# A change to a kernel

A Trainium2 kernel in raw Bass. Each change is traced through the code before it is run; then its result is given, and at the end why.

## The inputs

The reference program's inputs, by name, type and shape:

~~~text
L0_attn_x: float32 [1, 2048, 128]
L0_attn_W_in: float32 [128, 288]
L0_attn_w_conv: float32 [4, 1, 288]
L0_attn_b_conv: float32 [288]
L0_attn_theta: float32 [1, 1, 32, 4, 4]
L0_attn_decay_slopes: float32 [28]
L0_attn_anchor_slopes: float32 [4]
L0_attn_score_scale: float32 [32]
L0_attn_deriv_logits: float32 [3]
L0_attn_norm_scale: float32 [32]
L0_attn_W_re: float32 [16, 4]
L0_attn_W_im: float32 [16, 4]
L0_attn_W_out: float32 [128, 128]
L0_ffn_router_w: float32 [64, 128]
L0_ffn_correction_bias: float32 [64]
L0_ffn_up_w: float32 [64, 128, 64]
L0_ffn_down_w: float32 [64, 64, 128]
L0_ffn_shared_up_w: float32 [128, 256]
L0_ffn_shared_down_w: float32 [256, 128]
L0_c: float32 [1, 128]
L0_wmod: float32 [128, 768]
L1_attn_Wqa: float32 [128, 64]
L1_attn_Wqb: float32 [64, 128]
L1_attn_Wkva: float32 [128, 32]
L1_attn_Wkvb: float32 [32, 64]
L1_attn_Wout: float32 [128, 128]
L1_attn_bout: float32 [128]
L1_ffn_w_router: float32 [128, 8]
L1_ffn_w_gating: float32 [128, 8]
L1_ffn_w_gate: float32 [8, 128, 512]
L1_ffn_w_up: float32 [8, 128, 512]
L1_ffn_w_down: float32 [8, 512, 128]
L1_c: float32 [1, 128]
L1_wmod: float32 [128, 768]
~~~

## The kernel

This version passes the check below. Parts that the changes do not touch are left out, as marked.

~~~python
from contextlib import ExitStack
import concourse.bass as bass
from concourse import mybir
F32 = mybir.dt.float32
BF16 = mybir.dt.bfloat16
ALU = mybir.AluOpType
ACT = mybir.ActivationFunctionType
AX_X = mybir.AxisListType.X
P = 128
T = 2048
D = 128
NT = T // P
CW = 512
NC = T // CW
TPC = CW // P
K0, H0, M0 = 32, 4, 4
TAPS = 4
E0, I0, ISH = 64, 64, 256
NG0, GE0, TOPG, TOPK = 8, 8, 4, 8
GP = 4
NPAIR = E0 // 2
NLOAD = NPAIR // GP
NSH = ISH // P
H1, G1, HD = 16, 4, 8
QL, KVL = 64, 32
HPG = H1 // G1
NSPLIT = 3
KROWS = NSPLIT * NSPLIT * HD
E1, F1 = 8, 512
FT = F1 // P
PI = 3.1415925
HALF_PI = 1.5707963267948966
INV_2PI = 0.15915494309189535
TWO_PI_HI = 6.28125
TWO_PI_LO = 0.0019353071795864769
ROUND = 12582912.0
BIG = 1.0e30
EPS = 1e-5
def p1_units():
    return [(t, u) for t in range(NT) for u in range(t // TPC + 1)]
def p2_steps():
    return [(c, j) for c in range(NC) for j in range(TPC * c + TPC)]
def adaln_two_layers(nc, A, out):
    ctx = ExitStack()
    with ctx:
        def sb(name, shape, dt=F32):
            return ctx.enter_context(nc.sbuf_tensor(name, shape, dt))
        def sem(name):
            return ctx.enter_context(nc.semaphore(name))
        xt = sb("xt", [P, NT, D])
        xn = sb("xn", [P, NT, D])
        PAD = TAPS - 1
        hT = sb("hT", [P, PAD + T])
        wslot = sb("wslot", [P, 2, 1536])
        ident = sb("ident", [P, P])
        identb = sb("identb", [P, P], BF16)
        maskqk = sb("maskqk", [P, P], BF16)
        maskkq = sb("maskkq", [P, P], BF16)
        blk = sb("blk", [P, P])
        stats = sb("stats", [P, NT, 6])
        mv = sb("mv", [P, NT, 2])
        sd = sb("sd", [P, NT])
        rstd = sb("rstd", [P, NT])
        modc = sb("modc", [P, 2, 8])
        gar = sb("gar", [P, 2, D])
        wo0 = sb("wo0", [P, D])
        wo1 = sb("wo1", [P, D])
        bo1 = sb("bo1", [P, D])
        wqa = sb("wqa", [P, QL])
        wkva = sb("wkva", [P, KVL])
        wqb = sb("wqb", [QL, 2, D])
        wkvb = sb("wkvb", [KVL, G1 * HD * 2])
        wkk = sb("wkk", [KVL, 3, G1 * HD])
        wr1 = sb("wr1", [P, 2 * E1])
        rwn = sb("rwn", [E0, D])
        rwT = sb("rwT", [P, E0])
        cbias = sb("cbias", [P, E0])
        tri = sb("tri", [P, NG0, NG0])
        tiny = sb("tiny", [P, 64])
        AW = 40000
        arena = sb("arena", [P, AW])
        ps = ctx.enter_context(nc.psum_tensor("ps", [P, 8, CW], F32))
        at = [0]
        def take(shape, dt=F32, parts=P):
            n = 1
            for s in shape:
                n *= s
            words = n if dt == F32 else (n + 1) // 2
            v = arena[0:parts, at[0]:at[0] + words]
            at[0] += words
            assert at[0] <= AW, at[0]
            if dt != F32:
                v = v.bitcast(dt)
            if len(shape) > 1:
                names = "abcd"[:len(shape)]
                v = v.rearrange("p (" + " ".join(names) + ") -> p " + " ".join(names),
                                **{names[i]: shape[i] for i in range(1, len(shape))})
            return v
        wmod = take([2, 6 * D])
        scb = take([2, P])
        win = take([2 * D + K0])
        wcv = take([TAPS, 2 * D + K0])
        wfold = take([TAPS, 3, P])
        wrows = take([2, M0, H0])
        bd = take([2, M0, K0, H0])
        tw = take([T])
        pw = take([T])
        gate = take([T])
        yg = xn[:, :, :].rearrange("p n d -> p (n d)")
        den = take([T])
        xv = take([2, CW])
        phi = take([2, M0, CW])
        ang = take([2, M0, CW])
        nums = take([2, 2 * M0, CW])
        sqs = take([2 * M0, CW])
        pw_poly = take([2, CW])
        tmp = take([3, CW])
        ssq = take([CW])
        fac = take([2, CW])
        at[0] = 0
        scores = take([NT, E0])
        sfc = take([NT, E0])
        msk = take([NT, E0])
        b1 = take([NT, E0])
        b2 = take([NT, E0])
        comb3 = take([NT, 3, E0], BF16)
        combT = take([T], BF16)
        combL = take([T], BF16)
        sel = take([NPAIR, P], BF16)
        gsm = take([10, NT * NG0])
        top8 = take([NT, 8])
        wsum = take([3, NT])
        wsh = take([2, ISH])
        relu = take([2, CW])
        gsq = take([2, CW])
        hid = take([2, CW])
        yT = take([T])
        assert at[0] <= AW
        at[0] = 0
        qst = take([H1, T], BF16)
        kst = take([G1, T], BF16)
        vaug = take([NT, G1, 32])
        ropec = take([T])
        ropes = take([T])
        rope_at = at[0]
        latq = take([2, CW])
        latk = take([2, CW])
        ra = take([2, CW])
        rb = take([2, CW])
        rk = take([2, CW])
        rl = take([2, CW])
        q3 = take([2, NSPLIT, CW], BF16)
        k3 = take([2, NSPLIT, CW], BF16)
        probs = arena[:, rope_at:rope_at + 2 * HPG * CW].rearrange("p (a b c) -> p a b c", a=2, b=HPG)
        mx = take([HPG, NT, NC])
        nmx = take([HPG * NT])
        nres = take([HPG * NT])
        nm2 = take([2, HPG * NT], BF16)
        nrow = take([P], BF16)
        oT = take([CW])
        rden = take([TPC, HPG])
        otok = xn
        oTT = take([2, CW])
        at[0] = 0
        hcw = take([E1, T])
        silg = take([2, CW])
        hid1 = take([2, CW])
        lg = take([NT, 2 * E1])
        ex = take([NT, 2 * E1])
        cw = take([NT, E1])
        sm = take([6, NT * 2])
        y1T = take([T])
        obuf = take([NT, D])
        qs_dram = nc.dram_tensor("q_parts", [NSPLIT, P, T], BF16).ap()
        ks_dram = nc.dram_tensor("k_parts", [NSPLIT, G1 * HD, T], BF16).ap()
        ld_x = [sem(f"ld_x{c}") for c in range(NC)]
        ld_mod = sem("ld_mod")
        ld_a = sem("ld_a")
        ld_const = sem("ld_const")
        ld_small = sem("ld_small")
        ld_b = sem("ld_b")
        ld_c = sem("ld_c")
        ld_sel = sem("ld_sel")
        ld_rope = sem("ld_rope")
        ld_w0 = [sem(f"ld_w0_{i}") for i in range(2)]
        ld_w1 = [sem(f"ld_w1_{i}") for i in range(2)]
        st_qk = [sem(f"st_qk{b}") for b in range(2)]
        ld_kst = sem("ld_kst")
        ld_qst = [sem(f"ld_qst{g}") for g in range(G1)]
        ld_nm = [sem(f"ld_nm{g}") for g in range(G1)]
        st_out = sem("st_out")
        s_v = sem("s_v")
        s_a = sem("s_a")
        pad_zero = sem("pad_zero")
        silu_c = sem("silu_c")
        scb_ready = sem("scb_ready")
        mod_mm = sem("mod_mm")
        mod_ready = sem("mod_ready")
        slope_in = sem("slope_in")
        slope_e = sem("slope_e")
        slope_u = sem("slope_u")
        slope_l = sem("slope_l")
        slope_ready = sem("slope_ready")
        fold_ready = sem("fold_ready")
        tw_ready = sem("tw_ready")
        dl_max = sem("dl_max")
        dl_exp = sem("dl_exp")
        bd_ready = sem("bd_ready")
        wo_ready = sem("wo_ready")
        N_LN = 4
        ln_var = [sem(f"ln_var{i}") for i in range(N_LN)]
        ln_sd = [sem(f"ln_sd{i}") for i in range(N_LN)]
        ln_xn = [sem(f"ln_xn{i}") for i in range(N_LN)]
        ln_tr = [sem(f"ln_tr{i}") for i in range(N_LN)]
        ln_h = [sem(f"ln_h{i}") for i in range(N_LN)]
        zs_mm = sem("zs_mm")
        zs_lin = sem("zs_lin")
        zs_exp = sem("zs_exp")
        pw_ready = sem("pw_ready")
        zv_mm = sem("zv_mm")
        zg_mm = sem("zg_mm")
        xv_ready = sem("xv_ready")
        gate_ready = sem("gate_ready")
        phi_ready = sem("phi_ready")
        trig_ready = sem("trig_ready")
        num_ready = sem("num_ready")
        sq_ready = sem("sq_ready")
        y_mm = sem("y_mm")
        ss_mm = sem("ss_mm")
        q_ready = sem("q_ready")
        rt_ready = sem("rt_ready")
        yg_ready = sem("yg_ready")
        o0_mm = sem("o0_mm")
        x1_ready = sem("x1_ready")
        rw_tr = sem("rw_tr")
        rw_ready = sem("rw_ready")
        lg_mm = sem("lg_mm")
        sig_ready = sem("sig_ready")
        sh_up = sem("sh_up")
        sh_hid = sem("sh_hid")
        sh_down = sem("sh_down")
        comb_ready = sem("comb_ready")
        comb_tr = sem("comb_tr")
        comb_T = sem("comb_T")
        moe_up = sem("moe_up")
        moe_cb = sem("moe_cb")
        moe_relu = sem("moe_relu")
        moe_g = sem("moe_g")
        moe_hid = sem("moe_hid")
        moe_down = sem("moe_down")
        y0_ready = sem("y0_ready")
        y0_tr = sem("y0_tr")
        x2_ready = sem("x2_ready")
        wk_ready = sem("wk_ready")
        kones = sem("kones")
        vzero = sem("vzero")
        mxinit = sem("mxinit")
        lat_mm = sem("lat_mm")
        lat_ready = sem("lat_ready")
        qk_mm = sem("qk_mm")
        v_mm = sem("v_mm")
        v_ready = sem("v_ready")
        rope_done = sem("rope_done")
        split_ready = sem("split_ready")
        x2b_ready = sem("x2b_ready")
        p1_mm = sem("p1_mm")
        p1_max = sem("p1_max")
        nm_ready = sem("nm_ready")
        nm_tr = sem("nm_tr")
        nm_row = sem("nm_row")
        p2_mm = sem("p2_mm")
        p2_exp = sem("p2_exp")
        pv_mm = sem("pv_mm")
        o_copy = sem("o_copy")
        o_tr = sem("o_tr")
        o_norm = sem("o_norm")
        ot_tr = sem("ot_tr")
        ot_ready = sem("ot_ready")
        o1_mm = sem("o1_mm")
        x3_ready = sem("x3_ready")
        lg1_mm = sem("lg1_mm")
        lg1_max = sem("lg1_max")
        lg1_exp = sem("lg1_exp")
        cw_ready = sem("cw_ready")
        cw_tr = sem("cw_tr")
        hcw_ready = sem("hcw_ready")
        ffn_g = sem("ffn_g")
        ffn_u = sem("ffn_u")
        ffn_silu = sem("ffn_silu")
        ffn_hid = sem("ffn_hid")
        ffn_down = sem("ffn_down")
        y1_ready = sem("y1_ready")
        y1_tr = sem("y1_tr")
        out_ready = sem("out_ready")
        UNITS = p1_units()
        STEPS = p2_steps()
        NU, NS = len(UNITS), len(STEPS)
        PER_STEP = 5
        def moe_units(lo, hi):
            return [(k // NC, k % NC) for k in range(lo, hi)]
        MU = 2 * GP * NC
        assert MU == 2 * FT * NC
        N_IT0 = NLOAD // 2
        N_IT1 = E1 // 2
        def up0(slot, pair):
            return wslot[:, slot, pair * P:(pair + 1) * P]
        def down0(slot, pair):
            return wslot[:, slot, GP * P + pair * P:GP * P + (pair + 1) * P]
        def w1(slot, which, ft):
            return wslot[:, slot, which * F1 + ft * P:which * F1 + (ft + 1) * P]
        def tiles(c):
            return range(TPC * c, TPC * c + TPC)
        def chunk(c):
            return slice(c * CW, (c + 1) * CW)
        def bank_of(step_bank, w0, w1_):
            return ps[:, step_bank, w0:w1_]
        col = {n: i for i, n in enumerate(
            "c0 c1 sc0 sc1 bval bgate bs ssb ss slope nabs esl usl dsl msl rsl lsl zsl sp nsd".split())}
        def tc(name, n=1, parts=P):
            return tiny[0:parts, col[name]:col[name] + n]
# ... lines 321 to 333 left out
        def _(sp):
# ... lines 335 to 352 left out
            def by_head(dst, lo, n, src):
                sp.dma_start(dst[H0 * lo:H0 * (lo + n), :],
                             src.rearrange("(k h b) -> k h b", h=1, b=1).broadcast_to([n, H0, 1]))\
                  .then_inc(ld_small, 16)
# ... lines 357 to 380 left out
            def load0(slot, n):
                sp.dma_start(wslot[:, slot, 0:GP * P].rearrange("p (e f) -> p e f", f=I0),
                             up_v[:, bass.ds(2 * GP * n, 2 * GP), :]).then_inc(ld_w0[slot], 16)
                sp.dma_start(wslot[:, slot, GP * P:2 * GP * P].rearrange("p (n d) -> p n d", d=D),
                             down_v[:, bass.ds(GP * n, GP), :]).then_inc(ld_w0[slot], 16)
            for slot in range(2):
                load0(slot, slot)
            for dst, name in ((wqa[:, :], "L1_attn_Wqa"), (wkva[:, :], "L1_attn_Wkva"),
                              (wqb[:, 0, :], "L1_attn_Wqb"), (wkvb[:, :], "L1_attn_Wkvb"),
                              (wo1[:, :], "L1_attn_Wout"), (wr1[:, 0:E1], "L1_ffn_w_router"),
                              (wr1[:, E1:2 * E1], "L1_ffn_w_gating"), (identb[:, :], "identb"),
                              (maskqk[:, :], "maskqk"), (maskkq[:, :], "maskkq")):
                sp.dma_start(dst, A[name]).then_inc(ld_c, 16)
            sp.dma_start(bo1[:, :], A["L1_attn_bout"].rearrange("(a n) -> a n", a=1).broadcast_to([P, D]))\
              .then_inc(ld_c, 16)
            sp.wait_ge(x1_ready, NC)
            sp.dma_start(wsh[:, 0, :], A["L0_ffn_shared_up_w"]).then_inc(ld_sel, 16)
            sp.dma_start(wsh[:, 1, :].rearrange("p (n d) -> p n d", d=D),
                         A["L0_ffn_shared_down_w"].rearrange("(n p) d -> p n d", p=P)).then_inc(ld_sel, 16)
            sp.dma_start(sel, A["sel"].rearrange("p (n f) -> p n f", f=P)).then_inc(ld_sel, 16)
            with sp.Fori(1, N_IT0) as it:
                for slot in range(2):
                    sp.wait_ge(moe_down, it * MU + (slot * GP * NC - GP * NC))
                    load0(slot, it * 2 + slot)
            w1_views = [A["L1_ffn_w_gate"], A["L1_ffn_w_up"],
                        A["L1_ffn_w_down"].rearrange("e (n p) d -> e p n d", p=P)]
            def load1(slot, e):
                for which in range(2):
                    sp.dma_start(wslot[:, slot, which * F1:(which + 1) * F1],
                                 w1_views[which][bass.ds(e, 1), :, :].rearrange("a p n -> (a p) n"))\
                      .then_inc(ld_w1[slot], 16)
                sp.dma_start(wslot[:, slot, 2 * F1:3 * F1].rearrange("p (n d) -> p n d", d=D),
                             w1_views[2][bass.ds(e, 1), :, :, :].rearrange("a p n d -> (a p) n d"))\
                  .then_inc(ld_w1[slot], 16)
            sp.wait_ge(x2_ready, NC)
            sp.dma_start(ropec, A["ropec"]).then_inc(ld_rope, 16)
            sp.dma_start(ropes, A["ropes"]).then_inc(ld_rope, 16)
            for slot in range(2):
                load1(slot, slot)
            for c in range(NC):
                sp.wait_ge(split_ready, 2 * c + 2)
                sp.dma_start(qs_dram[:, :, chunk(c)].rearrange("s p t -> p s t"), q3[:, c % 2])\
                  .then_inc(st_qk[c % 2], 16)
                sp.dma_start(ks_dram[:, :, chunk(c)].rearrange("s p t -> p s t"),
                             k3[0:G1 * HD, c % 2]).then_inc(st_qk[c % 2], 16)
            for b in range(2):
                sp.wait_ge(st_qk[b], 16 * NC)
            sp.wait_ge(kones, 1)
            def rows(a, b):
                return slice((a * NSPLIT + b) * HD, (a * NSPLIT + b + 1) * HD)
            for a in range(NSPLIT):
                for b in range(NSPLIT):
                    sp.dma_start(kst[rows(a, b), :, :],
                                 ks_dram[b].rearrange("(g d) t -> d g t", d=HD)).then_inc(ld_kst, 16)
            for g in range(G1):
                for a in range(NSPLIT):
                    for b in range(NSPLIT):
                        sp.dma_start(qst[rows(a, b), HPG * g:HPG * g + HPG, :],
                                     qs_dram[a, HPG * HD * g:HPG * HD * (g + 1), :]
                                     .rearrange("(h d) t -> d h t", d=HD)).then_inc(ld_qst[g], 16)
            for g in range(G1):
                sp.wait_ge(nm_row, g + 1)
                for s in range(2):
                    sp.dma_start(qst[KROWS + s:KROWS + s + 1, HPG * g:HPG * g + HPG, :]
                                 .rearrange("p h t -> p (h t)"),
                                 nrow[s * HPG * NT:(s + 1) * HPG * NT, :]).then_inc(ld_nm[g], 16)
            with sp.Fori(1, N_IT1) as it:
                for slot in range(2):
                    sp.wait_ge(ffn_down, it * MU + (slot * FT * NC - FT * NC))
                    load1(slot, it * 2 + slot)
            out_v = out.rearrange("a (n p) d -> p (a n) d", p=P)
            for c in range(NC):
                sp.wait_ge(out_ready, c + 1)
                sp.dma_start(out_v[:, TPC * c:TPC * c + TPC, :], obuf[:, TPC * c:TPC * c + TPC, :])\
                  .then_inc(st_out, 16)
            sp.wait_ge(st_out, 16 * NC)
        @block.gpsimd
        def _(pool):
            nc.gpsimd.memset(hT[:, 0:PAD], 0.0).then_inc(pad_zero, 1)
            pool.wait_ge(x2_ready, NC)
            nc.gpsimd.memset(kst[64:96, :, :], 1.0).then_inc(kones, 1)
            pool.wait_ge(kones, 1)
            nc.gpsimd.memset(vaug, 0.0).then_inc(vzero, 1)
            pool.wait_ge(vzero, 1)
            nc.gpsimd.memset(vaug[:, :, :, HD:HD + 1], 1.0).then_inc(vzero, 1)
            pool.wait_ge(vzero, 2)
            nc.gpsimd.memset(mx, -BIG).then_inc(mxinit, 1)
        @block.tensor
        def _(pe):
            mm = nc.tensor.matmul
            def norm(i):
                for c in range(NC):
                    pe.wait_ge(ln_xn[i], c + 1)
                    if c == 0 and i == 0:
                        pe.wait_ge(ld_const, 32)
                    if c >= 2:
                        pe.wait_ge(ln_h[i], c - 1)
                    for k, t in enumerate(tiles(c)):
                        last = nc.tensor.transpose(ps[:, c % 2, k * P:(k + 1) * P], xn[:, t, :], ident[:, :])
                    last.then_inc(ln_tr[i], 1)
            pe.wait_ge(ld_mod, 64)
            pe.wait_ge(scb_ready, 2)
            for l in range(2):
                mm(ps[:, 2, l * P:(l + 1) * P], scb[:, l, :], wmod[:, l, 2 * D:3 * D], start=True, stop=True)
                for n, j in enumerate((0, 1, 3, 4, 5)):
                    last = mm(ps[:, 3, 8 * l + n:8 * l + n + 1], wmod[:, l, j * D:(j + 1) * D],
                              tc("sc0" if l == 0 else "sc1"), start=True, stop=True)
            last.then_inc(mod_mm, 1)
            norm(0)
            def project(bank, grp, c, done):
                for k in range(TAPS):
                    last = mm(ps[:, bank, :], wfold[:, k, grp, :], hT[:, c * CW + k:c * CW + k + CW],
                              start=(k == 0), stop=(k == TAPS - 1))
                last.then_inc(done, 1)
            pe.wait_ge(fold_ready, 3)
            pe.wait_ge(pad_zero, 1)
            pe.wait_ge(mod_ready, 1)
            for c in range(NC):
                pe.wait_ge(ln_h[0], c + 1)
                if c >= 2:
                    pe.wait_ge(zs_lin, c - 1)
                project(2 + c % 2, 2, c, zs_mm)
            def mix(c):
                pe.wait_ge(num_ready, 2 * M0 * (c + 1))
                if c == 0:
                    pe.wait_ge(bd_ready, 1)
                if c >= 2:
                    pe.wait_ge(yg_ready, c - 1)
                for n in range(2 * M0):
                    last = mm(ps[:, 6 + c % 2, :], bd[:, n // M0, n % M0].rearrange("p k j -> p (k j)"),
                              nums[:, c % 2, n, :], start=(n == 0), stop=(n == 2 * M0 - 1))
                last.then_inc(y_mm, 1)
                pe.wait_ge(sq_ready, c + 1)
                for n in range(2 * M0):
                    last = mm(ps[:, c % 2, :], blk[:, :], sqs[:, n, :], start=(n == 0), stop=(n == 2 * M0 - 1))
                last.then_inc(ss_mm, 1)
            def out0(c):
                pe.wait_ge(yg_ready, c + 1)
                if c == 0:
                    pe.wait_ge(wo_ready, 1)
                pe.wait_ge(zs_lin, NC)
                if c >= 2:
                    pe.wait_ge(x1_ready, c - 1)
                for k, t in enumerate(tiles(c)):
                    last = mm(ps[:, 2 + c % 2, k * P:(k + 1) * P], yg[:, t * P:(t + 1) * P], wo0[:, :],
                              start=True, stop=True)
                last.then_inc(o0_mm, 1)
            for c in range(NC):
# ... lines 529 to 545 left out
            for c in range(NC):
                pe.wait_ge(ln_h[1], c + 1)
                for t in tiles(c):
                    last = mm(ps[:, 2 + t // 8, (t % 8) * E0:(t % 8 + 1) * E0],
                              hT[:, PAD + t * P:PAD + (t + 1) * P], rwT[:, :], start=True, stop=True)
            last.then_inc(lg_mm, 1)
            def rhs(c):
                return hT[:, PAD + c * CW:PAD + (c + 1) * CW]
            pe.wait_ge(ld_sel, 48)
            def shared_up(n):
                if n >= 2:
                    pe.wait_ge(sh_hid, n - 1)
                mm(ps[:, n % 2, :], wsh[:, 0, (n // NC) * P:(n // NC + 1) * P], rhs(n % NC),
                   start=True, stop=True).then_inc(sh_up, 1)
            def shared_down(n):
                pe.wait_ge(sh_hid, n + 1)
                mm(ps[:, 4 + n % NC, :], wsh[:, 1, (n // NC) * P:(n // NC + 1) * P], hid[:, n % 2, :],
                   start=(n < NC), stop=False).then_inc(sh_down, 1)
            NSU = NSH * NC
            for n in range(NSU + 1):
# ... lines 566 to 581 left out
            def look0(base, k, slot_of):
                pair, c = k // NC, k % NC
                slot = (pair // GP) % 2
                if k % (GP * NC) == 0:
                    pe.wait_ge(ld_w0[slot], slot_of(slot))
                mm(ps[:, k % 2, :], up0(slot, pair % GP), rhs(c), start=True, stop=True).then_inc(moe_up, 1)
                w = sel[:, bass.ds(base + pair, 1), :].rearrange("p a f -> p (a f)")
                mm(ps[:, 2 + k % 2, :], w, combT[:, chunk(c)], start=True, stop=False)
                wl = sel[0:E0, bass.ds(base + pair, 1), :].rearrange("p a f -> p (a f)")
                mm(ps[:, 2 + k % 2, :], wl, combL[0:E0, chunk(c)], start=False, stop=True).then_inc(moe_cb, 1)
            def sum0(n0, k, last_one):
                pair, c = k // NC, k % NC
                pe.wait_ge(moe_hid, n0 + (k + 1))
                mm(ps[:, 4 + c, :], down0((pair // GP) % 2, pair % GP), hid[:, k % 2, :],
                   start=False, stop=last_one).then_inc(moe_down, 1)
            for k in range(2):
                look0(0, k, lambda s: 32)
            with pe.Fori(0, N_IT0 - 1) as it:
                for k in range(MU):
                    sum0(it * MU, k, False)
                    if k + 2 < MU:
                        look0(it * (2 * GP), k + 2, lambda s: it * 32 + 32)
                    else:
                        look0(it * (2 * GP) + 2 * GP, k + 2 - MU, lambda s: it * 32 + 64)
            for k in range(MU):
                sum0((N_IT0 - 1) * MU, k, k >= MU - NC)
                if k + 2 < MU:
                    look0((N_IT0 - 1) * 2 * GP, k + 2, lambda s: N_IT0 * 32)
            for c in range(NC):
                pe.wait_ge(y0_ready, c + 1)
                if c >= 2:
                    pe.wait_ge(x2_ready, c - 1)
                for k in range(TPC):
                    last = nc.tensor.transpose(ps[:, 2 + c % 2, k * P:(k + 1) * P],
                                               yT[:, c * CW + k * P:c * CW + (k + 1) * P], ident[:, :])
                last.then_inc(y0_tr, 1)
            norm(2)
            pe.wait_ge(wk_ready, 1)
            for c in range(NC):
                pe.wait_ge(ln_h[2], c + 1)
                if c >= 1:
                    pe.wait_ge(v_ready, c)
                mm(ps[0:QL, 2, :], wqa[:, :], rhs(c), start=True, stop=True)
                mm(ps[0:KVL, 3, :], wkva[:, :], rhs(c), start=True, stop=True).then_inc(lat_mm, 1)
                pe.wait_ge(lat_ready, 2 * c + 2)
                if c >= 1:
                    pe.wait_ge(rope_done, 4 * c)
                mm(ps[:, 4, :], wqb[:, 0, :], latq[0:QL, c % 2, :], start=True, stop=True)
                mm(ps[:, 5, :], wqb[:, 1, :], latq[0:QL, c % 2, :], start=True, stop=True)
                mm(ps[0:32, 6, :], wkk[:, 0, :], latk[0:KVL, c % 2, :], start=True, stop=True)
                mm(ps[0:32, 7, :], wkk[:, 1, :], latk[0:KVL, c % 2, :], start=True, stop=True).then_inc(qk_mm, 1)
                for k in range(TPC):
                    last = mm(ps[:, 2, k * 32:(k + 1) * 32], latk[0:KVL, c % 2, k * P:(k + 1) * P], wkk[:, 2, :],
                              start=True, stop=True)
                last.then_inc(v_mm, 1)
            def p1_unit(g, n):
                t, u = UNITS[n]
                diag = u == t // TPC
                w = (t % TPC + 1) * P if diag else CW
                for i in range(HPG):
                    m = (g * NU + n) * HPG + i
                    if m >= 2:
                        pe.wait_ge(p1_max, m - 1)
                    b = m % 2
                    q = qst[0:KROWS, HPG * g + i, t * P:(t + 1) * P]
                    full = w - P if diag else w
                    if full:
                        last = mm(ps[:, b, 0:full], q, kst[0:KROWS, g, u * CW:u * CW + full], start=True, stop=True)
                    if diag:
                        mm(ps[:, b, full:w], q, kst[0:KROWS, g, u * CW + full:u * CW + w], start=True, stop=False)
                        last = mm(ps[:, b, full:w], identb[:, :], maskqk[:, :], start=False, stop=True)
                    last.then_inc(p1_mm, 1)
            def p2_scores(g, s, pair):
                c, j = STEPS[s]
                off = max(0, j - TPC * c) * P
                n = 2 * (g * NS + s) + pair
                if n >= 2:
                    pe.wait_ge(p2_exp, n - 1)
                for i in (2 * pair, 2 * pair + 1):
                    k = kst[0:KROWS + 2, g, j * P:(j + 1) * P]
                    q = qst[0:KROWS + 2, HPG * g + i, chunk(c)]
                    full = off
                    if j >= TPC * c:
                        full = off + P
                        mm(ps[:, 2 + i, off:full], k, q[:, off:full], start=True, stop=False)
                        last = mm(ps[:, 2 + i, off:full], identb[:, :], maskkq[:, :], start=False, stop=True)
                    if full < CW:
                        last = mm(ps[:, 2 + i, full:CW], k, q[:, full:CW], start=True, stop=True)
                last.then_inc(p2_mm, 1)
            def p2_values(g, s):
                c, j = STEPS[s]
                off = max(0, j - TPC * c) * P
                pe.wait_ge(p2_exp, 2 * (g * NS + s) + 2)
                nchunk = g * NC + c
                if j == 0 and nchunk >= 1:
                    pe.wait_ge(o_copy, nchunk)
                for i in range(HPG):
                    last = mm(ps[32 * i:32 * i + 32, 6, off:CW], vaug[:, j, g, :],
                              probs[:, s % 2, i, off:CW], start=(j == 0), stop=(j == TPC * c + TPC - 1),
                              tile_position=(0, 32 * i))
                last.then_inc(pv_mm, 1)
            def turn_maxima(g):
                pe.wait_ge(nm_ready, g + 1)
                if g >= 1:
                    pe.wait_ge(o_norm, (g - 1) * NC + 3)
                nc.tensor.transpose(ps[:, 7, 0:P // 2].bitcast(BF16), nm2.rearrange("p s n -> p (s n)"),
                                    identb[:, :]).then_inc(nm_tr, 1)
            def turn_out(g, c):
                pe.wait_ge(o_copy, g * NC + c + 1)
                if g * NC + c >= 1:
                    pe.wait_ge(o_norm, g * NC + c)
                pe.wait_ge(nm_row, min(g + 2, G1) if c == NC - 1 else g + 1)
                for k in range(TPC):
                    last = nc.tensor.transpose(ps[:, 7, k * P:(k + 1) * P], oT[:, k * P:(k + 1) * P], ident[:, :])
                last.then_inc(o_tr, 1)
            pe.wait_ge(v_ready, NC)
            pe.wait_ge(rope_done, 4 * NC)
            pe.wait_ge(ld_kst, 16 * NSPLIT * NSPLIT)
            pe.wait_ge(ld_qst[0], 16 * NSPLIT * NSPLIT)
            for n in range(NU):
                p1_unit(0, n)
            turn_maxima(0)
            for g in range(G1):
                if g + 1 < G1:
                    pe.wait_ge(ld_qst[g + 1], 16 * NSPLIT * NSPLIT)
                pe.wait_ge(ld_nm[g], 32)
                at_unit = 0
                for s in range(NS):
                    p2_scores(g, s, 0)
# ... lines 711 to 726 left out
            for c in range(NC):
# ... lines 728 to 736 left out
                for k in range(TPC):
                    last = mm(ps[:, 2 * (c % 2) + 1, k * P:(k + 1) * P], oTT[:, c % 2, k * P:(k + 1) * P], wo1[:, :],
                              start=True, stop=True)
                last.then_inc(o1_mm, 1)
            pe.wait_ge(x3_ready, NC)
            norm(3)
            for c in range(NC):
                pe.wait_ge(ln_h[3], c + 1)
                for t in tiles(c):
                    last = mm(ps[:, 2, t * 2 * E1:(t + 1) * 2 * E1], hT[:, PAD + t * P:PAD + (t + 1) * P], wr1[:, :],
                              start=True, stop=True)
            last.then_inc(lg1_mm, 1)
            pe.wait_ge(cw_ready, 1)
            for e in range(E1):
                for c in range(NC):
# ... lines 752 to 754 left out
                    for k, t in enumerate(tiles(c)):
                        last = nc.tensor.matmul(ps[:, 4 + n % 4, k * P:(k + 1) * P],
                                                cw[:, t, e:e + 1].broadcast_to([P, P]), ident[:, :],
                                                is_transpose=True, start=True, stop=True)
                    last.then_inc(cw_tr, 1)
            def look1(e0, k, loaded):
                e, ft, c = k // (FT * NC), k // NC % FT, k % NC
                if k % (FT * NC) == 0:
                    pe.wait_ge(ld_w1[e], loaded)
                mm(ps[:, k % 2, :], w1(e, 0, ft), rhs(c), start=True, stop=True).then_inc(ffn_g, 1)
                hw = hcw[:, bass.ds(e0 + e, 1), chunk(c)].rearrange("p a t -> p (a t)")
                mm(ps[:, 2 + k % 2, :], w1(e, 1, ft), hw, start=True, stop=True).then_inc(ffn_u, 1)
            def sum1(n0, k, first, last_one):
                e, ft, c = k // (FT * NC), k // NC % FT, k % NC
                pe.wait_ge(ffn_hid, n0 + (k + 1))
                mm(ps[:, 4 + c, :], w1(e, 2, ft), hid1[:, k % 2, :], start=first, stop=last_one)\
                    .then_inc(ffn_down, 1)
# ... lines 772 to 774 left out
            for k in range(MU):
                sum1(0, k, k < NC, False)
                if k + 2 < MU:
                    look1(0, k + 2, 48)
                else:
                    look1(2, k + 2 - MU, 96)
            with pe.Fori(1, N_IT1 - 1) as it:
                for k in range(MU):
                    sum1(it * MU, k, False, False)
                    if k + 2 < MU:
                        look1(it * 2, k + 2, it * 48 + 48)
                    else:
                        look1(it * 2 + 2, k + 2 - MU, it * 48 + 96)
            for k in range(MU):
                sum1((N_IT1 - 1) * MU, k, False, k >= MU - NC)
                if k + 2 < MU:
                    look1((N_IT1 - 1) * 2, k + 2, 48 * N_IT1)
# ... lines 792 to 800 left out
        def _(act):
            a = nc.scalar.activation
            own = [0]
            def step(ins):
                own[0] += 1
                ins.then_inc(s_a, 1)
            def settle():
                act.wait_ge(s_a, own[0])
            def norm(i):
                act.wait_ge(ln_var[i], 1)
                a(sd[:, :], mv[:, :, 1], ACT.Sqrt).then_inc(ln_sd[i], 1)
                l, j = i // 2, 2 * (i % 2)
                if i == 0:
                    act.wait_ge(mod_ready, 1)
                for c in range(NC):
                    act.wait_ge(ln_tr[i], c + 1)
                    a(hT[:, PAD + c * CW:PAD + (c + 1) * CW], ps[:, c % 2, :], ACT.Identity,
                      bias=modc[:, l, j:j + 1], scale=modc[:, l, j + 1:j + 2]).then_inc(ln_h[i], 1)
# ... lines 819 to 833 left out
            for c in range(NC):
                act.wait_ge(zs_lin, c + 1)
                a(pw[:, chunk(c)], pw[:, chunk(c)], ACT.Exp).then_inc(zs_exp, 1)
            def values(c):
                act.wait_ge(zv_mm, c + 1)
                if c >= 2:
                    act.wait_ge(phi_ready, c - 1)
                a(xv[:, c % 2, :], ps[:, 4, :], ACT.Identity, bias=tc("bval")).then_inc(xv_ready, 1)
                act.wait_ge(zg_mm, c + 1)
                a(gate[:, chunk(c)], ps[:, 5, :], ACT.Silu, bias=tc("bgate")).then_inc(gate_ready, 1)
            def trig(c):
                act.wait_ge(phi_ready, c + 1)
                step(a(ang[:, c % 2], phi[:, c % 2], ACT.Abs))
                settle()
                step(a(ang[:, c % 2], ang[:, c % 2], ACT.Sin, bias=nsc, scale=-1.0))
                step(a(phi[:, c % 2], phi[:, c % 2], ACT.Sin))
                settle()
                nc.scalar.activation(nsc_copy, nsc, ACT.Copy).then_inc(trig_ready, 1)
            def squares(c):
                act.wait_ge(num_ready, 2 * M0 * (c + 1))
                if c >= 1:
                    act.wait_ge(ss_mm, c)
                a(sqs, nums[:, c % 2], ACT.Square).then_inc(sq_ready, 1)
            def root(c):
                act.wait_ge(q_ready, c + 1)
                a(ssq, ssq, ACT.Sqrt).then_inc(rt_ready, 1)
# ... lines 860 to 882 left out
            for c in range(NC):
                act.wait_ge(comb_tr, c + 1)
                a(combT[:, chunk(c)], ps[:, 2, 0:CW // 2].bitcast(BF16), ACT.Copy).then_inc(comb_T, 1)
                a(combL[0:E0, chunk(c)], ps[0:E0, 3, 0:CW // 2].bitcast(BF16), ACT.Copy).then_inc(comb_T, 1)
            def relu_unit(n0, k):
                act.wait_ge(moe_up, n0 + (k + 1))
                a(relu[:, k % 2, :], ps[:, k % 2, :], ACT.Relu).then_inc(moe_relu, 1)
# ... lines 890 to 892 left out
            for c in range(NC):
                if c == 0:
                    act.wait_ge(moe_down, N_IT0 * MU)
                a(yT[:, chunk(c)], ps[:, 4 + c, :], ACT.Copy, scale=modc[:, 0, 4:5]).then_inc(y0_ready, 1)
            norm(2)
            for c in range(NC):
# ... lines 899 to 901 left out
                act.wait_ge(v_mm, c + 1)
                act.wait_ge(vzero, 2)
                a(vaug[:, TPC * c:TPC * c + TPC, :, 0:HD],
                  ps[:, 2, 0:TPC * 32].rearrange("p (n g d) -> p n g d", g=G1, d=HD), ACT.Copy)\
# ... lines 906 to 926 left out
            def silu_unit(n0, k):
                act.wait_ge(ffn_g, n0 + (k + 1))
                a(silg[:, k % 2, :], ps[:, k % 2, :], ACT.Silu).then_inc(ffn_silu, 1)
# ... lines 930 to 932 left out
            for c in range(NC):
                if c == 0:
                    act.wait_ge(ffn_down, N_IT1 * MU)
                a(y1T[:, chunk(c)], ps[:, 4 + c, :], ACT.Copy, scale=modc[:, 1, 4:5]).then_inc(y1_ready, 1)
        @block.vector
        def _(dve):
            v = nc.vector
            own = [0]
            def step(ins):
                own[0] += 1
                ins.then_inc(s_v, 1)
            def settle():
                dve.wait_ge(s_v, own[0])
            def chain(ins):
                step(ins)
                settle()
# ... lines 949 to 986 left out
            def x_loaded(c):
                dve.wait_ge(ld_x[c], 16)
# ... lines 989 to 998 left out
            chain(v.scalar_tensor_tensor(tc("sp"), tc("lsl"), tc("esl"), tc("rsl"), ALU.mult, ALU.mult))
            chain(v.tensor_tensor(tc("sp"), tc("sp"), tc("zsl"), ALU.add))
            chain(v.scalar_tensor_tensor(tc("sp"), tc("slope"), 0.0, tc("sp"), ALU.max, ALU.add))
            v.tensor_scalar(tc("nsd"), tc("sp"), -1.0, None, ALU.mult).then_inc(slope_ready, 1)
            v.tensor_reduce(dmax, dlog, AX_X, ALU.max, negate=True).then_inc(dl_max, 1)
            step(v.tensor_scalar(theta_n, theta_c, INV_2PI, None, ALU.mult))
            step(v.tensor_tensor(tc("ssb"), tc("bs"), tc("ss"), ALU.mult))
# ... lines 1006 to 1031 left out
            for c in range(NC):
                dve.wait_ge(zs_mm, c + 1)
                chain(v.tensor_scalar(pw[:, chunk(c)], ps[:, 2 + c % 2, :], tc("ss"), tc("ssb"), ALU.mult, ALU.add))
                v.tensor_scalar(pw[:, chunk(c)], pw[:, chunk(c)], 20.0, -20.0, ALU.min, ALU.max).then_inc(zs_lin, 1)
            dve.wait_ge(tw_ready, 1)
            for c in range(NC):
                dve.wait_ge(zs_exp, c + 1)
                v.tensor_tensor(pw[:, chunk(c)], pw[:, chunk(c)], tw[:, chunk(c)], ALU.mult).then_inc(pw_ready, 1)
            def front(c):
                b = c % 2
# ... lines 1042 to 1052 left out
                if c == 0:
                    dve.wait_ge(pw_ready, NC)
                step(v.scalar_tensor_tensor(pw_poly[:, b, :], tmp[:, 0, :], dw[:, 0:1], pw[:, chunk(c)],
                                            ALU.add, ALU.mult))
                settle()
                chain(v.scalar_tensor_tensor(phi[:, b], ang[:, b], -TWO_PI_LO, phi[:, b], ALU.mult, ALU.add))
                v.tensor_scalar(phi[:, b], phi[:, b], PI, -PI, ALU.min, ALU.max).then_inc(phi_ready, 1)
            def back(c):
# ... lines 1061 to 1065 left out
                prev = den[:, c * CW - 1:c * CW] if c else 0.0
                step(v.tensor_tensor_scan(den[:, chunk(c)], ones_b, pw[:, chunk(c)], prev, ALU.mult, ALU.add))
                settle()
                if c >= 2:
# ... lines 1070 to 1075 left out
            def tail(c):
                chain(v.tensor_scalar(tmp[:, 1, :], den[:, chunk(c)], 1e-4, None, ALU.max))
                chain(v.scalar_tensor_tensor(tmp[:, 1, :], tmp[:, 1, :], EPS, tmp[:, 1, :], ALU.mult, ALU.mult))
                dve.wait_ge(ss_mm, c + 1)
                v.scalar_tensor_tensor(ssq, ps[:, c % 2, :], 1.0 / (2 * H0 * M0), tmp[:, 1, :], ALU.mult, ALU.add)\
                    .then_inc(q_ready, 1)
                dve.wait_ge(rt_ready, c + 1)
                chain(v.reciprocal(fac[:, 0, :], ssq))
                dve.wait_ge(gate_ready, c + 1)
                chain(v.tensor_tensor(fac[:, 1, :], fac[:, 0, :], gate[:, chunk(c)], ALU.mult))
                dve.wait_ge(y_mm, c + 1)
                v.tensor_tensor(yg[:, chunk(c)], ps[:, 6 + c % 2, :], fac[:, 1, :], ALU.mult).then_inc(yg_ready, 1)
            def residual(c, bank, mm_done, done):
                dve.wait_ge(mm_done, c + 1)
                v.tensor_tensor(xt[:, TPC * c:TPC * c + TPC, :].rearrange("p n d -> p (n d)"),
                                ps[:, bank, :],
                                xt[:, TPC * c:TPC * c + TPC, :].rearrange("p n d -> p (n d)"), ALU.add)\
                    .then_inc(done, 1)
# ... lines 1094 to 1096 left out
            for c in range(NC):
# ... lines 1098 to 1102 left out
                if c >= 2:
                    residual(c - 2, 2 + c % 2, o0_mm, x1_ready)
            tail(NC - 1)
            residual(NC - 2, 2 + NC % 2, o0_mm, x1_ready)
            residual(NC - 1, 2 + (NC - 1) % 2, o0_mm, x1_ready)
            norm(1, lambda c: dve.wait_ge(x1_ready, c + 1))
            dve.wait_ge(sig_ready, 1)
            chain(v.tensor_tensor(sfc, scores, cbias[:, :].unsqueeze(1).broadcast_to([P, NT, E0]), ALU.add))
            NGT = NT * NG0
# ... lines 1112 to 1115 left out
            def per_group(x):
                return x.unsqueeze(2).broadcast_to([P, NGT, GE0])
# ... lines 1118 to 1155 left out
            def square_unit(n0, k):
                dve.wait_ge(moe_relu, n0 + (k + 1))
                v.tensor_tensor(gsq[:, k % 2, :], ps[:, k % 2, :], relu[:, k % 2, :], ALU.mult).then_inc(moe_g, 1)
                dve.wait_ge(moe_cb, n0 + (k + 1))
                dve.wait_ge(moe_g, n0 + (k + 1))
                v.tensor_tensor(hid[:, k % 2, :], ps[:, 2 + k % 2, :], gsq[:, k % 2, :], ALU.mult)\
                    .then_inc(moe_hid, 1)
# ... lines 1163 to 1165 left out
            for c in range(NC):
                residual(c, 2 + c % 2, y0_tr, x2_ready)
            norm(2, lambda c: dve.wait_ge(x2_ready, c + 1))
            dve.wait_ge(ld_c, 16 * 11)
            swap = wqb[:, 1, :].rearrange("p (n two) -> p n two", two=2)
# ... lines 1171 to 1184 left out
            for c in range(NC):
                dve.wait_ge(qk_mm, c + 1)
                b = c % 2
                cs, sn = ropec[:, chunk(c)], ropes[:, chunk(c)]
                KR = G1 * HD
                v.tensor_tensor(ra[:, b, :], ps[:, 4, :], cs, ALU.mult).then_inc(rope_done, 1)
# ... lines 1191 to 1212 left out
            def p1_unit(g, n):
                t, u = UNITS[n]
                w = (t % TPC + 1) * P if u == t // TPC else CW
                for i in range(HPG):
                    m = (g * NU + n) * HPG + i
                    dve.wait_ge(p1_mm, m + 1)
                    v.tensor_reduce(mx[:, i, t, u:u + 1], ps[:, m % 2, 0:w], AX_X, ALU.max).then_inc(p1_max, 1)
            def maxima(g):
                dve.wait_ge(p1_max, (g + 1) * NU * HPG)
                chain(v.tensor_reduce(nmx, mx.rearrange("p h n u -> p (h n) u"), AX_X, ALU.max, negate=True))
                if g >= 1:
                    dve.wait_ge(nm_tr, g)
                chain(v.tensor_copy(nm2[:, 0, :], nmx))
                chain(v.tensor_tensor(nres, nmx, nm2[:, 0, :], ALU.subtract))
                v.tensor_copy(nm2[:, 1, :], nres).then_inc(nm_ready, 1)
            def maxima_rows(g):
                dve.wait_ge(nm_tr, g + 1)
                if g >= 1:
                    dve.wait_ge(ld_nm[g - 1], 32)
                v.tensor_copy(nrow, ps[:, 7, 0:P // 2].bitcast(BF16)).then_inc(nm_row, 1)
            def copy_out(g, c):
                n = 0
                for cc in range(c + 1):
                    n += TPC * cc + TPC
                dve.wait_ge(pv_mm, g * NS + n)
                if g * NC + c >= 1:
                    dve.wait_ge(o_tr, g * NC + c)
                v.tensor_copy(oT, ps[:, 6, :]).then_inc(o_copy, 1)
            def divide_out(g, c):
                dve.wait_ge(o_tr, g * NC + c + 1)
                o = ps[:, 7, :].rearrange("p (n h w) -> p n h w", h=HPG, w=32)
                chain(v.reciprocal(rden, o[:, :, :, HD]))
                for k in range(TPC):
                    last = v.tensor_tensor(otok[:, TPC * c + k, g * HPG * HD:(g + 1) * HPG * HD]
                                           .rearrange("p (h d) -> p h d", d=HD),
                                           o[:, k, :, 0:HD], rden[:, k, :].unsqueeze(2).broadcast_to([P, HPG, HD]),
                                           ALU.mult)
                last.then_inc(o_norm, 1)
# ... lines 1251 to 1294 left out
            for e in range(E1):
                for c in range(NC):
                    n = e * NC + c
                    dve.wait_ge(cw_tr, n + 1)
                    v.tensor_tensor(hcw[:, e, chunk(c)], ps[:, 4 + n % 4, :],
                                    hT[:, PAD + c * CW:PAD + (c + 1) * CW], ALU.mult).then_inc(hcw_ready, 1)
            def gated_unit(n0, k):
                dve.wait_ge(ffn_silu, n0 + (k + 1))
                dve.wait_ge(ffn_u, n0 + (k + 1))
                v.tensor_tensor(hid1[:, k % 2, :], ps[:, 2 + k % 2, :], silg[:, k % 2, :], ALU.mult)\
                    .then_inc(ffn_hid, 1)
# ... lines 1306 to 1313 left out
_INS = ['L0_attn_x', 'L0_attn_W_in', 'L0_attn_w_conv', 'L0_attn_b_conv', 'L0_attn_theta', 'L0_attn_decay_slopes',
# ... lines 1315 to 1322 left out
    def bf16_bits(x):
        return (x.astype(f32).view(np.uint32) >> 16).astype(np.uint16)
# ... lines 1325 to 1349 left out
def kernel(**inputs):
    import numpy as np
    import concourse.bacc as bacc
    from concourse.bass_utils import run_bass_kernel_spmd
    nc = bacc.Bacc("TRN2", target_bir_lowering=False, num_devices=1)
    arrays, aps = {}, {}
    every = {name: np.ascontiguousarray(inputs[name]) for name in _INS}
    every.update(_constants())
    for name, a in every.items():
        arrays[f"in_{name}"] = a
        aps[name] = nc.dram_tensor(f"in_{name}", a.shape, mybir.dt.from_np(a.dtype), kind="ExternalInput").ap()
        if a.dtype == np.uint16:
            aps[name] = aps[name].bitcast(BF16)
    out = nc.dram_tensor("out_0", (1, T, D), F32, kind="ExternalOutput").ap()
# ... lines 1364 to 1367 left out
~~~

## The check

Each version is built for the chip and then run in the instruction-level simulator with its race detector on. The run must end, and the outputs must be finite and agree with the reference within bounds. A version can fail by a data race, a semaphore race, a deadlock, NaN or inf, wrong values, a read of memory that it has not written, or a refusal by the build. The simulator fills memory that was never written with NaN and refuses most reads of bytes that still belong to an earlier tile.

## Change 1, to the kernel above

~~~diff
--- before.py
+++ after.py
@@ -77,7 +77,7 @@
         cbias = sb("cbias", [P, E0])
         tri = sb("tri", [P, NG0, NG0])
         tiny = sb("tiny", [P, 64])
-        AW = 40000
+        AW = 40800
         arena = sb("arena", [P, AW])
         ps = ctx.enter_context(nc.psum_tensor("ps", [P, 8, CW], F32))
         at = [0]
@@ -135,11 +135,11 @@
         gsq = take([2, CW])
         hid = take([2, CW])
         yT = take([T])
-        assert at[0] <= AW
-        at[0] = 0
         qst = take([H1, T], BF16)
         kst = take([G1, T], BF16)
         vaug = take([NT, G1, 32])
+        mx = take([HPG, NT, NC])
+        at[0] = 0
         ropec = take([T])
         ropes = take([T])
         rope_at = at[0]
@@ -152,7 +152,6 @@
         q3 = take([2, NSPLIT, CW], BF16)
         k3 = take([2, NSPLIT, CW], BF16)
         probs = arena[:, rope_at:rope_at + 2 * HPG * CW].rearrange("p (a b c) -> p a b c", a=2, b=HPG)
-        mx = take([HPG, NT, NC])
         nmx = take([HPG * NT])
         nres = take([HPG * NT])
         nm2 = take([2, HPG * NT], BF16)
@@ -161,6 +160,7 @@
         rden = take([TPC, HPG])
         otok = xn
         oTT = take([2, CW])
+        assert at[0] <= 18000
         at[0] = 0
         hcw = take([E1, T])
         silg = take([2, CW])
@@ -253,6 +253,7 @@
         x2_ready = sem("x2_ready")
         wk_ready = sem("wk_ready")
         kones = sem("kones")
+        qzero = sem("qzero")
         vzero = sem("vzero")
         mxinit = sem("mxinit")
         lat_mm = sem("lat_mm")
@@ -426,6 +427,7 @@
             for b in range(2):
                 sp.wait_ge(st_qk[b], 16 * NC)
             sp.wait_ge(kones, 1)
+            sp.wait_ge(qzero, 1)
             def rows(a, b):
                 return slice((a * NSPLIT + b) * HD, (a * NSPLIT + b + 1) * HD)
             for a in range(NSPLIT):
@@ -457,13 +459,12 @@
         @block.gpsimd
         def _(pool):
             nc.gpsimd.memset(hT[:, 0:PAD], 0.0).then_inc(pad_zero, 1)
-            pool.wait_ge(x2_ready, NC)
-            nc.gpsimd.memset(kst[64:96, :, :], 1.0).then_inc(kones, 1)
-            pool.wait_ge(kones, 1)
+            pool.wait_ge(x1_ready, NC)
+            nc.gpsimd.memset(kst[64:P, :, :], 1.0).then_inc(kones, 1)
+            nc.gpsimd.memset(qst[64:P, :, :].rearrange("p h t -> p (h t)").bitcast(F32), 0.0).then_inc(qzero, 1)
             nc.gpsimd.memset(vaug, 0.0).then_inc(vzero, 1)
             pool.wait_ge(vzero, 1)
             nc.gpsimd.memset(vaug[:, :, :, HD:HD + 1], 1.0).then_inc(vzero, 1)
-            pool.wait_ge(vzero, 2)
             nc.gpsimd.memset(mx, -BIG).then_inc(mxinit, 1)
         @block.tensor
         def _(pe):
@@ -643,12 +644,12 @@
                     if m >= 2:
                         pe.wait_ge(p1_max, m - 1)
                     b = m % 2
-                    q = qst[0:KROWS, HPG * g + i, t * P:(t + 1) * P]
+                    q = qst[:, HPG * g + i, t * P:(t + 1) * P]
                     full = w - P if diag else w
                     if full:
-                        last = mm(ps[:, b, 0:full], q, kst[0:KROWS, g, u * CW:u * CW + full], start=True, stop=True)
+                        last = mm(ps[:, b, 0:full], q, kst[:, g, u * CW:u * CW + full], start=True, stop=True)
                     if diag:
-                        mm(ps[:, b, full:w], q, kst[0:KROWS, g, u * CW + full:u * CW + w], start=True, stop=False)
+                        mm(ps[:, b, full:w], q, kst[:, g, u * CW + full:u * CW + w], start=True, stop=False)
                         last = mm(ps[:, b, full:w], identb[:, :], maskqk[:, :], start=False, stop=True)
                     last.then_inc(p1_mm, 1)
             def p2_scores(g, s, pair):
@@ -658,8 +659,8 @@
                 if n >= 2:
                     pe.wait_ge(p2_exp, n - 1)
                 for i in (2 * pair, 2 * pair + 1):
-                    k = kst[0:KROWS + 2, g, j * P:(j + 1) * P]
-                    q = qst[0:KROWS + 2, HPG * g + i, chunk(c)]
+                    k = kst[:, g, j * P:(j + 1) * P]
+                    q = qst[:, HPG * g + i, chunk(c)]
                     full = off
                     if j >= TPC * c:
                         full = off + P
~~~

### Trace

1. The diff, hunk by hunk.
- `AW` 40000 to 40800: `arena` grows by 800 words per partition.
- The `at[0] = 0` before `qst` goes: `qst`, `kst`, `vaug` and `mx` now follow `yT`; a new reset puts `ropec` onward at word 0.
- The old `mx` line goes, so `nmx` to `oTT` shift.
- New `assert at[0] <= 18000`.
- New semaphore `qzero`; SP waits on it before the `kst` and `qst` loads.
- Pool: waits `x1_ready` instead of `x2_ready`; `kst` memset covers 64:128; new zero memset of `qst[64:P]`; the waits on `kones` and `vzero >= 2` go.
- `p1_unit` and `p2_scores`: operands use all 128 partitions instead of 72 or 74.

2. Arena layout in words. Layer-0 MoE phase: five times 1024 = 5120; `comb3` 1536 to 6656; `combT`, `combL` 1024 each to 8704; `sel` 2048 to 10752; `gsm` 1280 to 12032; `top8` 128, `wsum` 48, `wsh` 512 to 12720; `relu`, `gsq`, `hid` 3072 to 15792; `yT` 2048 to 17840. Then `qst` 17840..34224, `kst` ..38320, `vaug` ..40368, `mx` ..40624, which is below 40800.
Reset group: `ropec`, `ropes` to 4096; six buffers of 1024 to 10240; `q3`, `k3` 1536 each to 13312; `nmx` 64, `nres` 64, `nm2` 64, `nrow` 64 to 13568; `oT` to 14080; `rden` 14096; `oTT` 15120. The assert holds, and 15120 is below the start of `qst`. `probs` is 4096..8192, clear of `nmx` onward as before.

3. SBUF bytes per partition. `xt` 8192, `xn` 8192, `hT` 8204, `wslot` 12288, `ident` 512, three bf16 masks 768, `blk` 512, `stats` 384, `mv` 128, `sd` 64, `rstd` 64, `modc` 64, `gar` 1024, `wo0`, `wo1`, `bo1` 1536, `wqa` 256, `wkva` 128, `wqb` 1024, `wkvb` 256, `wkk` 384, `wr1` 64, `rwn` 512, `rwT` 256, `cbias` 256, `tri` 256, `tiny` 256: 45580. `arena` 163200. Total of the printed tensors 208780. The Trainium skill, SBUF — State Buffer, gives about 208 KiB usable. The margin is about 4,000 bytes, more than alignment of 30 tensors would plausibly take. It fits.

4. Do the Pool memsets, now released at `x1_ready >= 4`, hit live layer-0 data? They touch 17840..40624. Phase-1 layout: `wmod` to `bd` end at 5536; `tw`, `pw`, `gate`, `den` to 13728; `xv` 14752; `phi` 14752..18848; `ang` ..22944; `nums` ..31136; `sqs` ..35232; `pw_poly` ..36256; `tmp` ..37792; `ssq` ..38304; `fac` ..39328. All from `phi` on overlap.
Chain for chunk 3: `x1_ready` 4 comes from `residual(NC - 1, ...)`, which waits `o0_mm >= 4`; `out0` waits `yg_ready >= c + 1`; the `yg` instruction is the last reader of `fac` and waits `y_mm`, which ends the PE reads of `nums`. `tail` waits `ss_mm` (PE read of `sqs`, after `sq_ready`, the ACT read of `nums`) and `rt_ready` (`ssq`); its `tmp` and `fac` writes are chained. `num_ready >= 8(c+1)` precedes `mix`, and `trig` settles before `trig_ready`. The readers of `phi`, `ang` and `pw_poly` in `back` are left out; each feeds a `nums` result that `mix` waits for. Apart from these left-out readers, the printed lines close the question.

5. Do the memsets hit MoE data? The MoE buffers end at 17840 and `qst` begins at 17840, with `yT` at 15792..17840. No shared word. SP's loads of `wsh` and `sel` after `x1_ready` also lie below.

6. Pool neighbours, now without waits. `kst[64:P]`, `qst[64:P]`, `vaug` and `mx` are disjoint word ranges, so unordered cores write different bytes. The one overlap, `vaug` zero then `vaug[..., HD:HD + 1]` one, keeps `pool.wait_ge(vzero, 1)`. ACT still waits `vzero >= 2`. The two removed waits ordered nothing else: `kones` is waited on by SP, and the reader's wait on `mxinit` is left out and unchanged. `vzero` has its increments separated by the wait, so value 1 has one source.

7. Legality of the new memset. Start partition 64, 64 partitions, SBUF. The view `p (h t)` of 32768 bf16 is contiguous; as F32 it is 16384 elements from word 17840, a 4-byte aligned start. The `vaug` and `kst` memsets have 2048 and 8192 elements. The count 16384 stays under the 32768 that overflows a 16-bit step field; the Trainium skill does not say what bound a GpSimd memset count has. This is a small open build risk, not a finding.

8. `ropec`, `ropes` now at 0..4096, over `scores`, `sfc`, `msk`, `b1`. SP loads them after `x2_ready >= 4`, which follows `y0_tr`, `y0_ready` and `moe_down`, downstream of routing. `latq` to `k3` at 4096..13312 overlay `comb3`, `combT`, `sel`, `relu`; their writers follow `norm(2)`, itself gated on `x2_ready`. `nmx` to `oTT` overlay `relu`, `gsq`, `hid` and are written later still. The reuse is ordered through `x2_ready`.

9. Who writes each partition of the wider operands? `kst`: DMA rows 0..71, memset 64..127 with ones; DMA follows `kones`. `qst`: DMA rows 0..71 for each group, memset 64..127 with zeros. Overlap 64..71 is ordered by `sp.wait_ge(qzero, 1)`; PE inherits it through `ld_kst` and `ld_qst[g]`. No unwritten row is read. Products on rows 74..127 are 1 × 0 = 0; rows 72, 73 in `p2_scores` give the negated maximum as before.

10. `p1_unit` now reads rows 72, 73 of `qst`, which the `ld_nm` DMAs write. Can these collide? `p1_unit(g, n)` reads heads 4g..4g+3. The DMA for g writes the same heads after `nm_row >= g + 1`. That needs `nm_tr >= g + 1`, then `nm_ready >= g + 1`, then `maxima(g)` with `p1_max >= (g + 1) * NU * HPG`. NU = 4·(1+2+3+4) = 40, so g = 0 waits 160, g = 1 waits 320, g = 3 waits 640: every reduce of group g, each after `p1_mm >= m + 1`. The Trainium skill, TensorE: Matmul & The Clock Gate, states matmuls end in program order, so the increment on `last` covers the earlier matmuls of the unit. All reads of group g precede the write, and they see zeros, so the maxima are unchanged. `p1_unit(g + 1)` reads other heads, which are other bytes. `p2_scores` follows `pe.wait_ge(ld_nm[g], 32)`.

11. Last phase: `hcw` 0..16384, through `obuf` near 23300, overlays attention buffers in a new arrangement. `lg`, `ex`, `cw` now fall in `qst`. All these writers follow `x3_ready >= 4` and `norm(3)`, downstream of `o1_mm`, the last `oTT` reader, and so of all score and value matmuls. PSUM banks and start flags are untouched; K = 128 is a legal contraction.

12. Weighing. No fault follows from the printed lines. The riskiest new accesses are the Pool memsets over the phase-1 buffers, closed by `pool.wait_ge(x1_ready, NC)`, and the read of rows 72, 73 in `p1_unit`, closed by `dve.wait_ge(p1_max, (g + 1) * NU * HPG)`. Residual risks are a build refusal on space or on the large memset, and an unseen phase-1 access not covered by `x1_ready`. The forecast is a pass.

Verdict before the run: it passes the check (chance of passing: 82 in 100).

### Result

The version failed with a data race.

~~~text
RaceCondition: Serialization hazard (Pool instruction with Q7 core 0 writing SBUF partitions 64-79 then Pool instruction with Q7 core 4 writing SBUF partitions 64-79): the earlier instruction is Pool instruction #7 and engine Pool is only synchronized with Pool instructions through #5 when the current instruction issues; two Q7 cores both reading, or both writing, the same 16 SBUF partitions at the same time can corrupt data and hang the Pool engine (seen on trn2 hardware). Make the Pool engine wait for the earlier instruction's completion before it issues the current one.
Earlier instruction:
I-272 :  PL Memset out=[dt.float32@arena_set+2629040:[[40800, 64], [1, 16384]]] mode=Const constant=0  update:S[qzero]++1
Current instruction:
I-273 :  PL Memset out=[dt.float32@arena_set+38320:[[40800, 128], [1, 2048]]] mode=Const constant=0  update:S[vzero]++1
~~~

## Trying a fix

The message pairs instruction #7, I-272, the zero fill of `qst[64:P]` (offset 64 × 40800 + 17840 = 2629040), with I-273, the `vaug` fill at word 38320. Pool cores are counted from the operand's start partition: a memset starting at 64 gives partitions 64-79 to core 0, one starting at 0 gives them to core 4. Disjoint words, which step 6 relied on, do not separate them. Removing `pool.wait_ge(kones, 1)` and inserting the `qst` fill with no wait after it left Pool synchronized only through #5. The `kst[64:P]` fill has the same slip against `vaug`. Both completions must be waited for just before the `vaug` fill. The `kst` and `qst` fills share a start, hence a core map, and need no wait between them; the `vaug` and `mx` fills all start at 0.

~~~diff
--- before.py
+++ after.py
@@ -463,4 +463,6 @@
             nc.gpsimd.memset(kst[64:P, :, :], 1.0).then_inc(kones, 1)
             nc.gpsimd.memset(qst[64:P, :, :].rearrange("p h t -> p (h t)").bitcast(F32), 0.0).then_inc(qzero, 1)
+            pool.wait_ge(kones, 1)
+            pool.wait_ge(qzero, 1)
             nc.gpsimd.memset(vaug, 0.0).then_inc(vzero, 1)
             pool.wait_ge(vzero, 1)
~~~

The two waits complete both fills that start at partition 64 before any Pool instruction that starts at 0, so no two cores share 64-79. The first `hT` fill is already ordered through `pad_zero` and `x1_ready`. Each awaited count has one producer and depends on nothing later, so no deadlock arises. The remaining risk is a hidden race in left-out lines over the moved buffers, or in the wider `qst` reads; the printed chains cover those, so a pass is likely. Chance of passing: 88 in 100.

The patched version passed the check.

The run confirms that the two waits cure the fault in the simulator (the patched version was not run on a chip). They give up only overlap between the `vaug` fill and the two before it. `pool.wait_ge(qzero, 1)` was not tested alone. The wait on `kones` may be redundant beside it, because the `kst` and `qst` fills share a core map and each core takes them in order. The forecast's "before any Pool instruction that starts at 0" is false: the `hT` fill starts at 0 and comes first. Its "the printed chains cover those" claims too much as well: the readers of `phi`, `ang` and `pw_poly` in `back` are left out, and for them the forecast rests on the run.

## Why change 1 failed

The rule comes from the message: two Q7 cores may not both write, or both read, the same 16 SBUF partitions at once, even at different bytes. The Trainium skill, GPSIMD Engine Reference, agrees that consecutive Pool instructions are no barrier between cores. Before the change, `pool.wait_ge(kones, 1)` protected the `vaug` memset from the one fill that started at another partition, `memset(kst[64:96, :, :], 1.0)`. The message says that this can corrupt data and hang the Pool engine on trn2.

The trace in hindsight. Step 6 went wrong: "disjoint word ranges, so unordered cores write different bytes" and "The two removed waits ordered nothing else". The word ranges are indeed disjoint, but it assumed that only shared bytes make a hazard between Pool instructions, and never compared start partitions. The wait on `kones` did order the `kst` fill before the `vaug` fill. Step 12 carried the error on: its "No fault follows from the printed lines" is false, since the printed Pool block holds the fault. For `pool.wait_ge(vzero, 2)` its conclusion held, since the patched version passed without that wait.

The printed code held the sign. The passing kernel had a wait between every two Pool memsets, including `kst[64:96]` and `vaug`, which share no byte. Step 7 noted "Start partition 64" but tested only legality.

Step 4 is 288 words low throughout: `bd` ends at 5824, not 5536, `phi` spans 15040..19136, and `fac` ends at 39616. Its conclusion on the overlap stands. The `vaug` offset and `qst` start of step 2 match the message. The build and space risks that steps 7 and 12 left open did not come true.

To carry over. When a change removes waits between consecutive GpSimd instructions or adds an instruction among them, compare their start partitions and partition ranges, not only their bytes. Two writes, or two reads, that cover the same partitions through different cores, here because they start at 64 and 0, need the first one's completion ordered before the second is issued, by a wait or an explicit drain, or through a chain of waits, as for the `hT` fill.
